# A change to a kernel

A Trainium2 kernel in raw Bass. Each change is traced through the code before it is run; then its result is given, and at the end why.

## The inputs

From the reference program:

~~~python
kernel_name = 'mk_gnn_preln_d4_gnn_r8_c51b7b'
~~~

The reference program's inputs, by name, type and shape:

~~~text
x: float32 [12500, 64]
src: int32 [400000]
dst: int32 [400000]
edge_attr_16: float32 [400000, 16]
edge_attr_64: float32 [400000, 64]
L0_gnn_W_l: float32 [64, 64]
L0_gnn_b_l: float32 [64]
L0_gnn_W_r: float32 [64, 64]
L0_gnn_b_r: float32 [64]
L0_gnn_W_e: float32 [16, 64]
L0_gnn_att: float32 [4, 16]
L0_gnn_bias: float32 [64]
L0_gnn_gamma: float32 [64]
L0_gnn_beta: float32 [64]
L1_gnn_W1: float32 [128, 64]
L1_gnn_b1: float32 [64]
L1_gnn_W2: float32 [64, 64]
L1_gnn_b2: float32 [64]
L2_gnn_W_att1: float32 [144, 144]
L2_gnn_b_att1: float32 [144]
L2_gnn_W_att2: float32 [1, 144]
L2_gnn_b_att2: float32 [1]
L2_gnn_W_lin: float32 [64, 64]
L2_gnn_b_lin: float32 [64]
L2_gnn_W_ih: float32 [192, 64]
L2_gnn_b_ih: float32 [192]
L2_gnn_W_hh: float32 [192, 64]
L2_gnn_b_hh: float32 [192]
L3_gnn_W1: float32 [64, 128]
L3_gnn_b1: float32 [128]
L3_gnn_ln_g: float32 [128]
L3_gnn_ln_b: float32 [128]
L3_gnn_W2: float32 [128, 64]
L3_gnn_b2: float32 [64]
L3_gnn_eps: float32 [1]
~~~

## The kernel

This version passes the check below. Parts that the changes do not touch are left out, as marked.

~~~python
from contextlib import ExitStack, contextmanager
import numpy as np
import concourse.bass as bass
from concourse import mybir
F32 = mybir.dt.float32
BF16 = mybir.dt.bfloat16
I32 = mybir.dt.int32
I16 = mybir.dt.int16
ALU = mybir.AluOpType
ACT = mybir.ActivationFunctionType
AX = mybir.AxisListType
P = 128
D = 64
DE = 16
T = 4
GE = T * P
SLOTS = 4
ATT = 2 * D + DE
# ... lines 19 to 22 left out
CB = 25
# ... lines 24 to 27 left out
LOW = 2.0 ** 99
# ... lines 29 to 31 left out
HEADS = 4
def at_least(eng, sem, value):
    if not isinstance(value, int) or value > 0:
        eng.wait_ge(sem, value)
def steps(eng, n, body, unroll=SLOTS, end=0, fill=None, filled=0):
# ... lines 37 to 53 left out
def before(g, k, r, by=1):
    return (g - by, (k - by) % SLOTS, r if k >= by else r - 1)
def after(g, k, r, unroll=SLOTS):
    return (g + 1, (k + 1) % unroll, r if k < unroll - 1 else r + 1)
def stage(f, lag, n, g, k, r, unroll=SLOTS):
    if not isinstance(g, int) or 0 <= g - lag < n:
        f(g - lag, (k - lag) % unroll, r + (k - lag) // unroll)
def pipeline(eng, n, body, late, unroll=SLOTS, fill=None, filled=0):
    steps(eng, n, body, unroll, end=1, fill=fill, filled=filled)
    for g in range(n, n + late):
        body(g, g % unroll, g // unroll)
# ... lines 65 to 74 left out
    def body(*at):
        for f, lag in stages:
            stage(f, lag, n, *at, unroll=2)
# ... lines 78 to 94 left out
    def body(j, u, i):
        for f, lag in stages:
            if not isinstance(j, int) or 0 <= j - lag < n:
                f(j - lag, (u - lag) % 2, i + (u - lag) // 2)
# ... lines 99 to 111 left out
def settle(eng):
    eng.nop(nofuse=True)
# ... lines 114 to 118 left out
ROWS = {}
for _name, _n in (("att", D), ("bias", D), ("gamma", D), ("beta", D), ("b2_l1", D), ("w_att2", ATT), ("b_att2", 1),
                  ("ln_g", 2 * D), ("ln_b", 2 * D), ("b2_l3", D), ("eps", 1)):
    ROWS[_name] = slice(ROWS["_end"] if ROWS else 0, (ROWS["_end"] if ROWS else 0) + _n)
    ROWS["_end"] = ROWS[_name].stop
def program(nc, x, src, dst, ea16, ea64, rowvec, wtab0, w_e, wtab1, w2, wtab2, watt_e, wgru, bgru, w1, w3, out):
    N, E = x.shape[0], src.shape[0]
    NBLK = -(-N // P)
    NB = NBLK + NBLK % 2
    assert E % (P * SORT_T) == 0 and NB < P and D == x.shape[1]
    NG = (E + NBLK * (GE - 1)) // GE
    NG = -(-NG // AHEAD) * AHEAD
    NT = (E + NBLK * (P - 1)) // P
    NT = -(-NT // (SLOTS * T)) * (SLOTS * T)
    EPP = E // P
    last_rows = N - P * (NBLK - 1)
    with ExitStack() as top:
        def dram(name, shape, dt=F32):
            return nc.dram_tensor(name, shape, dt).ap()
        def sb_in(ctx, name, shape, dt=F32):
            return ctx.enter_context(nc.sbuf_tensor(name, shape, dt))
        def ps_in(ctx, name, shape, dt=F32):
            return ctx.enter_context(nc.psum_tensor(name, shape, dt))
        held = []
        def sem_in(ctx, name):
            held.append(nc.alloc_semaphore(name))
            return held[-1]
# ... lines 146 to 172 left out
        identb = sb("identb", [P, P], BF16)
        iota_b = sb("iota_b", [P, P], BF16)
        pcol = sb("pcol", [P, 1])
        X = sb("X", [P, NB, D])
        H = sb("H", [P, NB, D])
        hw = H[:].rearrange("p b d -> p (b d)")
        blk = sb("blk", [P, NG], I32)
        rows = sb("rows", [P, ROWS["_end"]])
# ... lines 181 to 243 left out
        with phase() as ctx:
# ... lines 245 to 324 left out
            with nc.Block() as block:
# ... lines 326 to 389 left out
                def _(dve):
# ... lines 391 to 445 left out
                    for b in range(NB):
                        dve.wait_ge(s_pc[b % PIECES], 16 * (b // PIECES + 1))
                        at_least(dve, s_pu, b - 1)
                        dve.tensor_scalar(mask[:, b % 2, 0:SUB], piece[:, b % PIECES, :], node_id[:, b:b + 1], None, ALU.is_lt, ALU.add,
                                          accum_out=below_in[:, b:b + 1]).then_inc(s_pu, 1)
# ... lines 451 to 538 left out
                    lo, hi_, at0, ok, ok2, here, there = (cb[:, k:k + 1] for k in range(7))
# ... lines 540 to 598 left out
        ACC = sb("ACC", [P, NB + 1, HEADS * (D // HEADS + 1)])
        accw = ACC[:].rearrange("p b c -> p (b c)")
        Ein = lent(0, 2 * CB * D, F32).rearrange("p (k c d) -> p k c d", k=2, c=CB)
        G = lent(2 * CB * D, 3 * CB * D, F32).rearrange("p (k c d) -> p k c d", k=3, c=CB)
# ... lines 603 to 616 left out
        def in_place_of_h(ctx, *buffers):
# ... lines 618 to 661 left out
        def node_rows(layer, weights, gathered, kept, fold=False):
            NP = NB // 2
            with phase() as ctx:
# ... lines 665 to 674 left out
                with nc.Block() as block:
# ... lines 676 to 696 left out
                    def _(dve):
# ... lines 698 to 701 left out
                        def copy(j, k, r):
                            at_least(dve, s_t, j - 1)
                            settle(dve)
                            dve.tensor_copy(hb[:, k], H[:, bass.ds(j * 2, 2), :]).then_inc(s_hb, 1)
                        in_pairs(dve, NP, (copy, 0))
                    @block.tensor
                    def _(pe):
# ... lines 709 to 711 left out
                        def turn(j, k, r):
                            pe.wait_ge(s_hb, j + 1)
                            at_least(pe, s_hT, j - 1)
                            settle(pe)
                            for c in range(2):
                                mm = pe.transpose(ps_t[0:D, k, c * P:(c + 1) * P], hb[:, k, c, :], ident[:])
                            mm.then_inc(s_t, 1)
# ... lines 719 to 786 left out
        def target_attention():
            C = D // HEADS
            VC = C + 1
            F = HEADS * VC
            with phase() as ctx:
# ... lines 792 to 795 left out
                mo = sb_in(ctx, "t_mo", [P, 2, CB, HEADS])
# ... lines 797 to 806 left out
                ps_z = ps_in(ctx, "t_ps_z", [P, 5, 512])
# ... lines 808 to 821 left out
                att = rows[:, ROWS["att"]]
                def by_head(v, q):
                    return v[q].rearrange("p (h k c) -> p h k c", h=HEADS, k=VC)
                with nc.Block() as block:
# ... lines 826 to 849 left out
                        def body(*at):
                            stage(sources, -1, NCB, *at, unroll=COLS_U)
                            stage(loads, 0, NCB, *at, unroll=COLS_U)
                            stage(lambda *a: fill.load(sp, *a), 0, NCB, *at, unroll=COLS_U)
                            stage(stores, 2, NCB, *at, unroll=COLS_U)
# ... lines 855 to 862 left out
                        def body(g, k, r):
                            gathers(pool, G, tab0, idx, s_i, s_V, s_g, fill, g, k, r)
# ... lines 865 to 867 left out
                    def _(dve):
# ... lines 869 to 903 left out
                        def maxima(g, k, r):
# ... lines 905 to 934 left out
                        def body(*at):
                            stage(scores, 0, NCB, *at, unroll=COLS_U)
                            stage(maxima, 0, NCB, *at, unroll=COLS_U)
                            stage(spread, -1, NCB, *at, unroll=COLS_U)
                            stage(sums, 0, NCB, *at, unroll=COLS_U)
# ... lines 940 to 942 left out
                    def _(pe):
                        pe.wait_ge(s_w, 16 * 5)
                        def turn(g, k, r):
                            pe.wait_ge(s_a[k % 2], used(k, r, 2) * 16)
                            at_least(pe, s_eaT, g)
                            settle(pe)
                            for t in range(5):
                                mm = pe.transpose(ps_t[0:5 * DE, t * P:(t + 1) * P], eab[:, k % 2, t * 5:(t + 1) * 5, :], ident[:])
                            mm.then_inc(s_t, 1)
# ... lines 952 to 957 left out
                        def body(*at):
                            stage(turn, 0, NCB, *at, unroll=COLS_U)
                            stage(feature_rows, 0, NCB, *at, unroll=COLS_U)
                        by_columns(pe, NCB, body, 0)
                    @block.scalar
                    def _(act):
# ... lines 964 to 975 left out
                        def features(g, k, r):
                            act.wait_ge(s_t, g + 1)
                            at_least(act, s_z, g)
                            act.copy(eaT[:], ps_t[0:5 * DE, 0:5 * P]).then_inc(s_eaT, 1)
                        def weights(g, k, r):
                            act.wait_ge(s_dl, g + 1)
                            act.activation(by_head(V, k % 2)[:, :, C, 1:CW], dl[:], ACT.Exp).then_inc(s_p, 1)
                        def rescale(g, k, r):
# ... lines 984 to 994 left out
                        def body(*at):
                            stage(node_part, -1, NCB, *at, unroll=COLS_U)
                            stage(flags, -1, NCB, *at, unroll=COLS_U)
                            stage(features, -1, NCB, *at, unroll=COLS_U)
                            stage(weights, 0, NCB, *at, unroll=COLS_U)
                            stage(rescale, 0, NCB, *at, unroll=COLS_U)
                            stage(turned, 0, NCB, *at, unroll=COLS_U)
                            stage(lambda *a: fill.keys(act, *a), -2, NCB, *at, unroll=COLS_U)
# ... lines 1003 to 1083 left out
        def target_maximum():
# ... lines 1085 to 1087 left out
            with phase() as ctx:
# ... lines 1089 to 1099 left out
                ps_m = ps_in(ctx, "m_ps_m", [P, 2048])
# ... lines 1101 to 1110 left out
                with nc.Block() as block:
# ... lines 1112 to 1130 left out
                        def body(*at):
                            stage(sources, -1, NCB, *at, unroll=COLS_U)
                            stage(loads, 0, NCB, *at, unroll=COLS_U)
                            stage(lambda *a: fill.load(sp, *a), 0, NCB, *at, unroll=COLS_U)
                            stage(stores, 2, NCB, *at, unroll=COLS_U)
# ... lines 1136 to 1143 left out
                        def body(g, k, r):
                            gathers(pool, G, tab1, idx, s_i, s_z, s_g, fill, g, k, r)
# ... lines 1146 to 1178 left out
                        def body(*at):
                            stage(add, 0, NCB, *at, unroll=COLS_U)
                            stage(scan, 1, NCB, *at, unroll=COLS_U)
                            stage(spread, -1, NCB, *at, unroll=COLS_U)
# ... lines 1183 to 1185 left out
                    def _(pe):
                        pe.wait_ge(s_w, 32)
                        def turn(g, k, r, j):
                            at_least(pe, s_zT, g * NR2 + (j - 1))
                            settle(pe)
                            for i, pair in enumerate(rounds[j]):
                                n = 2 if 2 * pair + 1 < CB else 1
                                mm = pe.transpose(ps_t[0:n * D, j % 2, i * P:(i + 1) * P], zr[k % 2][:, 2 * pair:2 * pair + n, :], ident[:])
                            mm.then_inc(s_t, 1)
# ... lines 1195 to 1213 left out
                    def _(act):
                        def node_part(g, k, r):
# ... lines 1216 to 1219 left out
                            act.copy(Xv[q].rearrange("p (d c) -> p c d", c=CW)[:, 1:CW, :], Ein[:, q]).then_inc(s_xv, 1)
                        def flags(g, k, r):
# ... lines 1222 to 1225 left out
                            act.copy(Fl[q].rearrange("p (d c) -> p d c", c=CW)[:, :, 1:CW], bcast(flp[:, q], 1, D)).then_inc(s_F, 1)
# ... lines 1227 to 1231 left out
                        def copies(g, k, r):
                            for j in range(NR2):
# ... lines 1234 to 1237 left out
                                act.copy(zT[:, j % 2, 0:n], ps_t[:, j % 2, 0:n]).then_inc(s_zT, 1)
                        def messages(g, k, r):
# ... lines 1240 to 1243 left out
                            act.copy(Mv[q].rearrange("p (d c) -> p c d", c=CW)[:, 1:CW, :], ps_m[:, 0:CB * D].rearrange("p (c d) -> p c d", c=CB)).then_inc(s_mv, 1)
                        def turned(g, k, r):
# ... lines 1246 to 1249 left out
                            act.copy(So[:, q], Mv[q].rearrange("p (d c) -> p c d", c=CW)[:, 1:CW, :]).then_inc(s_So, 1)
# ... lines 1251 to 1258 left out
                        act.wait_ge(s_set, 4)
# ... lines 1260 to 1308 left out
        def node_tables(layer, weights, width, n_gather, table, fold=False):
# ... lines 1310 to 1312 left out
            with phase() as ctx:
# ... lines 1314 to 1324 left out
                with nc.Block() as block:
                    @block.sync
                    def _(sp):
                        sp.dma_start(w[:], weights).then_inc(s_w, 16)
# ... lines 1329 to 1339 left out
                    def _(dve):
                        dve.memset(hT[D:D + 1], 1.0).then_inc(s_one, 1)
                        if fold:
                            dve.wait_ge(s_w, 16)
                            dve.tensor_tensor(w[0:D, D:2 * D], w[0:D, D:2 * D], w[0:D, 0:D], ALU.subtract).then_inc(s_fold, 1)
                        def copy(j, k, r):
                            at_least(dve, s_t, j - 1)
                            settle(dve)
                            dve.tensor_copy(hb[:, k], H[:, bass.ds(j * 2, 2), :]).then_inc(s_hb, 1)
                        def keep(j, k, r):
# ... lines 1350 to 1352 left out
                            made = ps_w[:, k, :, n_gather:width]
# ... lines 1354 to 1357 left out
                            dve.tensor_tensor(rest[:], made, part[0], ALU.subtract).then_inc(s_r, 1)
# ... lines 1359 to 1363 left out
                            dve.tensor_tensor(part[2], rest[:], part[1], ALU.subtract).then_inc(s_pt, 1)
                        in_pairs(dve, NP, (copy, -2), (keep, 0))
                    @block.tensor
                    def _(pe):
# ... lines 1368 to 1370 left out
                        def turn(j, k, r):
                            pe.wait_ge(s_hb, j + 1)
                            at_least(pe, s_hT, j - 1)
                            settle(pe)
                            for c in range(2):
                                mm = pe.transpose(ps_t[0:D, k, c * P:(c + 1) * P], hb[:, k, c, :], ident[:])
                            mm.then_inc(s_t, 1)
                        def rows_of(j, k, r):
# ... lines 1379 to 1382 left out
                            for c in range(2):
                                mm = pe.matmul(ps_w[:, k, c, 0:width], hT[:, k, c, :], w[:], start=True, stop=True)
                            mm.then_inc(s_mm, 1)
                        in_pairs(pe, NP, (turn, -1), (rows_of, 0))
                    @block.scalar
                    def _(act):
                        def turned(j, k, r):
                            act.wait_ge(s_t, j + 1)
                            at_least(act, s_mm, j - 1)
                            act.copy(hT[0:D, k], ps_t[0:D, k, 0:2 * P].rearrange("d (c p) -> d c p", c=2)).then_inc(s_hT, 1)
                        def stage_rows(j, k, r):
                            act.wait_ge(s_mm, j + 1)
                            at_least(act, s_out[k], r * 16)
                            act.copy(staged[:, k], ps_w[:, k, :, 0:n_gather]).then_inc(s_st, 1)
# ... lines 1397 to 1400 left out
        def source_attention():
            U = AHEAD
            width, VC = ATT, D + 1
            GW = VC + DE
            PT = PT2
            att = rows[:, ROWS["w_att2"]]
            tpb = T // 2
            with phase() as ctx:
                def sbl(name, shape, dt=F32):
                    return sb_in(ctx, f"a_{name}", shape, dt)
# ... lines 1411 to 1417 stand in the diff
                ohN = sbl("ohN", [P, SLOTS, GE], BF16)
# ... lines 1419 to 1447 stand in the diff
                s_g = [sem_in(ctx, f"a_gathered{k}") for k in range(U)]
                def uses(k, r, slots=SLOTS):
                    return r * (U // slots) + (k // slots + 1)
                with nc.Block() as block:
                    @block.sync
                    def _(sp):
                        sp.wait_ge(s_wz, 1)
                        sp.dma_start(w[0:D, :], wtab2[0:D, 0:ATT]).then_inc(s_w, 16)
                        sp.dma_start(w[VC:GW, :], watt_e).then_inc(s_w, 16)
                        def edges(g, k, r):
# ... lines 1458 to 1462 left out
                            sp.dma_start(rs[:, k], rec[bass.ds(g * GE, GE), :].rearrange("(p t) c -> p t c", p=P)).then_inc(s_ld[k], 16)
                        def keys_out(g, k, r):
                            sp.wait_ge(s_lo, g + 1)
                            settle(sp)
                            sp.dma_start(keyc[bass.ds(g * GE, GE)].rearrange("(p t) -> p t", p=P), lo16[:, k]).then_inc(s_out[k], 16)
                        def keys_in(g, k, r):
# ... lines 1469 to 1471 left out
                            settle(sp)
                            sp.dma_start(row[:, k % 2], keyc[bass.ds(g * GE, GE)].partition_broadcast(P)).then_inc(s_row[k % 2], 16)
                        def body(*at):
                            stage(edges, 0, NG, *at, unroll=U)
                            stage(keys_out, 1, NG, *at, unroll=U)
                            stage(keys_in, 2, NG, *at, unroll=U)
# ... lines 1478 to 1484 stand in the diff
                            settle(pool)
                            for t in range(T):
                                pool.indirect_dma_start(G[:, k, t, 0:D], None, tab3,
                                                        bass.IndirectOffsetOnAxis(ap=rs[:, k, t, 1:2], axis=0)).then_inc(s_g[k], 16)
                        steps(pool, NG, body, unroll=U)
# ... lines 1490 to 1498 stand in the diff
                            at_least(dve, s_pen, g - SLOTS + 1)
# ... lines 1500 to 1563 stand in the diff
                        def turn(g, k, r):
                            pe.wait_ge(s_eac, g + 1)
                            pe.wait_ge(s_g[k], (r + 1) * (16 * T))
                            at_least(pe, s_gT, g)
                            settle(pe)
                            for t in range(T):
                                mm = pe.transpose(ps_t[0:GW, t * P:(t + 1) * P], G[:, k, t, :], ident[:])
# ... lines 1571 to 1622 stand in the diff
                            act.wait_ge(s_ld[k], (r + 1) * 16)
                            at_least(act, s_oh, g - U + 1)
                            settle(act)
                            act.copy(lo[:, k], rs[:, k, :, 0])
                            at_least(act, s_out[k], r * 16)
                            settle(act)
                            act.copy(lo16[:, k], rs[:, k, :, 0]).then_inc(s_lo, 1)
                        def features(g, k, r):
                            at_least(act, s_t, g - U + 1)
                            act.copy(G[:, k, :, VC:GW], ea_in[:, k]).then_inc(s_eac, 1)
                        def turned(g, k, r):
                            act.wait_ge(s_t, g + 1)
                            at_least(act, s_z, g - 1)
                            act.copy(gT[:, k % 2], ps_t[0:GW, :]).then_inc(s_gT, 1)
                        def penalty(g, k, r):
                            act.wait_ge(s_ohN, g + 1)
# ... lines 1639 to 1686 stand in the diff
                tab = lent(0, 2 * NT, I32).rearrange("p (o n) -> p o n", o=2)
                rs = sb_in(ctx, "g_rs", [P, SLOTS, T, REC], I32)
                ea = rs[:].bitcast(F32)[:, :, :, EA64:EA64 + D]
                G = sb_in(ctx, "g_G", [P, SLOTS, T, D])
                lo = sb_in(ctx, "g_lo", [P, T])
                oh = sb_in(ctx, "g_oh", [P, 2, T, P])
                z = sb_in(ctx, "g_z", [P, 2, T, D])
                zr = sb_in(ctx, "g_zr", [P, 2, T, D])
                ps_a = ps_in(ctx, "g_ps_a", [P, 2, T, P])
                ps_e = ps_in(ctx, "g_ps_e", [P, 2, 512])
                s_tab, s_lo, s_oh, s_e, s_z, s_zr, s_acc, s_done = (sem_in(ctx, "g_" + n) for n in (
                    "tables", "local_key", "onehot", "features_moved", "rows_added", "messages", "tile_sums", "tile_done"))
                s_ld = [sem_in(ctx, f"g_edges_landed{k}") for k in range(SLOTS)]
                s_g = [sem_in(ctx, f"g_gathered{k}") for k in range(SLOTS)]
                with nc.Block() as block:
                    @block.sync
                    def _(sp):
# ... lines 1704 to 1706 left out
                        def body(g, k, r):
                            at_least(sp, s_e, g - SLOTS + 1)
                            at_least(sp, s_lo, g - SLOTS + 1)
# ... lines 1710 to 1712 left out
                            for t in range(T // 2):
                                e = sp.value_load(tab[0:1, 1, bass.ds(g * T + t, 1)], min_val=0, max_val=(NG * T - 1) * P)
# ... lines 1715 to 1717 left out
                    def _(pool):
                        def body(g, k, r):
                            at_least(pool, s_z, g - SLOTS + 1)
                            pool.wait_ge(s_ld[k], (r + 1) * (16 * T))
                            settle(pool)
                            for t in range(T):
                                pool.indirect_dma_start(G[:, k, t, :], None, tab3,
                                                        bass.IndirectOffsetOnAxis(ap=rs[:, k, t, 1:2], axis=0)).then_inc(s_g[k], 16)
                        steps(pool, NGT, body)
                    @block.vector
                    def _(dve):
                        dve.wait_ge(s_tab, 32)
                        def group(g, k, r):
                            q = k % 2
                            dve.wait_ge(s_ld[k], (r + 1) * (16 * T))
                            at_least(dve, s_oh, g)
                            dve.tensor_copy(lo[:], rs[:, k, :, 0]).then_inc(s_lo, 1)
                            dve.wait_ge(s_lo, g + 1)
                            at_least(dve, s_acc, g - 1)
                            for t in range(T):
                                ins = dve.tensor_scalar(oh[:, q, t, :], iota_b[:], lo[:, t:t + 1], None, ALU.is_equal)
                            ins.then_inc(s_oh, 1)
# ... lines 1740 to 1742 left out
                            dve.tensor_tensor(z[:, q], ps_e[:, q, 0:T * D].rearrange("p (t d) -> p t d", t=T), G[:, k], ALU.add).then_inc(s_z, 1)
                        def keep(g, k, r):
                            for t in range(T):
                                blk_t = dve.value_load(tab[0:1, 0, bass.ds(g * T + t, 1)], min_val=0, max_val=NB)
                                acc = ACC[:, bass.ds(blk_t, 1), 0:D].rearrange("p a c -> p (a c)")
                                if t == 0:
                                    dve.wait_ge(s_acc, g + 1)
                                at_least(dve, s_done, g * T + t)
                                dve.tensor_tensor(acc, acc, ps_a[:, k % 2, t, 0:D], ALU.add).then_inc(s_done, 1)
                        def body(g, k, r):
                            group(g, k, r)
                            if not (isinstance(g, int) and g == 0):
                                keep(g - 1, (k - 1) % SLOTS, r if k else r - 1)
                        steps(dve, NGT, body)
                        keep(NGT - 1, SLOTS - 1, NGT // SLOTS - 1)
                    @block.scalar
                    def _(act):
                        act.wait_ge(s_tab, 32)
                        def upper_half(g, k, r):
                            at_least(act, s_e, g - SLOTS + 1)
# ... lines 1763 to 1769 left out
                        def features(g, k, r):
                            act.wait_ge(s_ld[k], (r + 1) * (16 * T))
                            at_least(act, s_z, g - 1)
                            settle(act)
                            act.copy(ps_e[:, k % 2, 0:T * D].rearrange("p (t d) -> p t d", t=T), ea[:, k]).then_inc(s_e, 1)
# ... lines 1775 to 1778 left out
                        def body(*at):
                            stage(features, -1, NGT, *at)
                            stage(relu, 0, NGT, *at)
                            stage(upper_half, -3, NGT, *at)
# ... lines 1783 to 1787 left out
                    def _(pe):
                        def body(g, k, r):
                            q = k % 2
                            pe.wait_ge(s_oh, g + 1)
# ... lines 1792 to 1795 left out
                            mm.then_inc(s_acc, 1)
                        steps(pe, NGT, body)
        def finish_gat():
            with phase() as ctx:
# ... lines 1800 to 1802 left out
                junk = sb_in(ctx, "b_junk", [P, P])
                epsc = sb_in(ctx, "b_eps", [P, 1])
                ps = ps_in(ctx, "b_ps", [P, 2, 512])
                s_v, s_sum, s_tot, s_std0, s_std, s_pre, s_gelu = (sem_in(ctx, "b_" + n) for n in (
# ... lines 1807 to 1809 left out
                acc = ACC[:, 0:NB, :].rearrange("p b (h c) -> p b h c", h=HEADS)
                C = D // HEADS
                with nc.Block() as block:
                    @block.vector
                    def _(dve):
# ... lines 1815 to 1822 left out
                        do(dve.tensor_tensor(O, O, bcast(rows[:, ROWS["bias"]], 1, NB), ALU.add))
# ... lines 1824 to 1826 left out
                        dve.tensor_reduce(small[:, 0], O.rearrange("p b d -> p d b"), AX.X, ALU.add).then_inc(s_sum, 1)
# ... lines 1828 to 1834 left out
                        dve.tensor_reduce(small[:, 2], Q.rearrange("p b d -> p d b"), AX.X, ALU.add).then_inc(s_sum, 1)
# ... lines 1836 to 1846 left out
                    def _(pe):
                        for i in range(2):
                            pe.wait_ge(s_sum, i + 1)
                            pe.matmul(ps[:, i, 0:D], ones[:], small[:, 2 * i], start=True, stop=True).then_inc(s_tot, 1)
                    @block.scalar
                    def _(act):
                        act.wait_ge(s_std0, 1)
                        act.activation(small[:, 0], small[:, 3], ACT.Sqrt, bias=epsc[:]).then_inc(s_std, 1)
                        act.wait_ge(s_pre, 1)
                        act.activation(Q, O, ACT.Gelu).then_inc(s_gelu, 1)
        def finish_gru():
            with phase() as ctx:
                w = sb_in(ctx, "r_w", [P, 5 * D])
                bias = sb_in(ctx, "r_bias", [2, 5 * D])
# ... lines 1861 to 1882 left out
                with nc.Block() as block:
# ... lines 1884 to 1898 left out
                    def _(dve):
# ... lines 1900 to 1926 left out
                        def copy(j, k, r):
                            at_least(dve, s_t, j - 1)
                            settle(dve)
                            dve.tensor_copy(hm[:, k, :, 0:D], at(H, j)).then_inc(s_cp, 1)
                            dve.tensor_copy(hm[:, k, :, D:2 * D], at(ACC, j)).then_inc(s_cp, 1)
# ... lines 1932 to 1937 left out
                        def blend(j, k, r):
# ... lines 1939 to 1950 left out
                            for c in range(2):
                                b = j * 2 + c
                                ins = dve.scalar_tensor_tensor(d[:, c], d[:, c], rd[:, 1, bass.ds(b, 1)], H[:, bass.ds(b, 1), :].rearrange("p a d -> p (a d)"),
# ... lines 1954 to 1960 left out
                    def _(pe):
# ... lines 1962 to 1967 left out
                        def turn(j, k, r):
                            pe.wait_ge(s_cp, j * 2 + 2)
                            at_least(pe, s_hmT, j - 1)
                            settle(pe)
                            for c in range(2):
                                mm = pe.transpose(ps_t[:, k, c * P:(c + 1) * P], hm[:, k, c, :], ident[:])
                            mm.then_inc(s_t, 1)
# ... lines 1975 to 1997 left out
        def finish_gine():
            DD = 2 * D
            with phase() as ctx:
# ... lines 2001 to 2015 left out
                with nc.Block() as block:
# ... lines 2017 to 2025 left out
                    def _(dve):
# ... lines 2027 to 2035 left out
                        def keep(j, k, r):
                            dve.wait_ge(s_mm, j + 1)
                            settle(dve)
                            dve.tensor_copy(room[:, bass.ds(j * 2, 2), 0:DD], ps_w[:, k]).then_inc(s_y, 1)
# ... lines 2040 to 2149 left out
def laid_out(i):
# ... lines 2151 to 2154 left out
    w1, att, hh = f("L1_gnn_W1"), f("L2_gnn_W_att1").T, f("L2_gnn_W_hh").T
# ... lines 2156 to 2189 left out
~~~

## The check

Each version is built for the chip and then run in the instruction-level simulator with its race detector on. The run must end, and the outputs must be finite and agree with the reference within bounds. A version can fail by a data race, a semaphore race, a deadlock, NaN or inf, wrong values, a read of memory that it has not written, or a refusal by the build. The simulator fills memory that was never written with NaN and refuses most reads of bytes that still belong to an earlier tile.

## Change 1, to the kernel above

~~~diff
--- before.py
+++ after.py
@@ -1411,7 +1411,12 @@
                 w = sbl("w_in", [GW, width])
                 rs = sbl("rs", [P, U, T, REC], I32)
                 ea_in = rs[:].bitcast(F32)[:, :, :, EA16:EA16 + DE]
-                G, oh = in_place_of_h(ctx, ("a_G", U, GW), ("a_oh", SLOTS, P))
+                taken = T * (U * GW + SLOTS * P)
+                assert taken + NG <= NB * D
+                G = hw[:, 0:T * U * GW].rearrange("p (k t c) -> p k t c", k=U, t=T)
+                oh = hw[:, T * U * GW:taken].rearrange("p (k t c) -> p k t c", k=SLOTS, t=T)
+                same = hw[:, taken:taken + NG]
+                less = sbl("less", [P, NG])
                 lo = sbl("lo", [P, U, T])
                 lo16 = sbl("lo16", [P, U, T], BF16)
                 row = sbl("row", [P, 2, GE], BF16)
@@ -1419,29 +1424,29 @@
                 pen = sbl("pen", [P, 2, GE], BF16)
                 gT = sbl("gT", [GW, 2, GE])
                 z = sbl("z", [P, T, width], BF16)
-                ss = sbl("ss", [P, T])
-                lg = sbl("lg", [P, T])
-                hi = sbl("hi", [P, T], BF16)
+                ss = sbl("ss", [P, 2, T])
+                lg = sbl("lg", [P, SLOTS, T])
+                hi = sbl("hi", [P, 2, T], BF16)
                 junk = sbl("junk", [P, GE], BF16)
-                mn = sbl("mn", [P, 1], BF16)
+                mn = sbl("mn", [P, 2], BF16)
                 mo = sbl("mo", [P, 2])
                 corr = sbl("corr", [P, SLOTS])
-                dd = sbl("dd", [P, T])
-                p = sbl("p", [P, T])
-                M = sbl("M", [P, NB + 1])
+                dd = sbl("dd", [P, 2, T])
+                p = sbl("p", [P, 2, T])
                 ps_t = ps_in(ctx, "a_ps_t", [P, GE])
-                ps_z = ps_in(ctx, "a_ps_z", [P, 2, 512])
-                ps_lb = ps_in(ctx, "a_ps_lb", [P, GE])
-                ps_m = ps_in(ctx, "a_ps_m", [P, 512])
-                ps_a = ps_in(ctx, "a_ps_a", [P, 2, 512])
-                zv = [ps_z[:, b, 0:tpb * width].rearrange("p (t c) -> p t c", t=tpb) for b in range(2)]
-                lbv = ps_lb[:].rearrange("n (p t) -> n t p", t=T)
+                ps_z = ps_in(ctx, "a_ps_z", [P, 2, 2, 512])
+                ps_lb = ps_in(ctx, "a_ps_lb", [P, 2, GE])
+                ps_s = ps_in(ctx, "a_ps_s", [P, 512])
+                ps_a = [ps_s[:, q * P:q * P + VC] for q in range(2)]
+                ps_m = [ps_s[:, (2 + q) * P:(2 + q) * P + T] for q in range(2)]
+                zv = [[ps_z[:, q, b, 0:tpb * width].rearrange("p (t c) -> p t c", t=tpb) for b in range(2)] for q in range(2)]
+                lbv = [ps_lb[:, q].rearrange("n (p t) -> n t p", t=T) for q in range(2)]
                 (s_w, s_wz, s_set, s_lo, s_eac, s_t, s_gT, s_ohN, s_pen, s_z, s_sum, s_hi, s_lg, s_lb, s_mn,
-                 s_mo, s_mb, s_corr, s_me, s_d0, s_d, s_p, s_oh, s_acc, s_done) = (sem_in(ctx, "a_" + n) for n in (
+                 s_mo, s_corr, s_me, s_d0, s_d, s_p, s_oh, s_acc, s_done, s_same) = (sem_in(ctx, "a_" + n) for n in (
                     "weights", "weights_zero", "maxima_and_ones_set", "local_keys", "ea_together", "inputs_turned", "inputs_ready", "onehot_nodes",
                     "penalty", "edge_rows", "score_sums", "score_high", "score", "scores_spread",
-                    "new_max", "old_max", "max_stored", "rescale", "edge_max", "score_less_max", "exponent", "weight", "onehot_weighted",
-                    "group_sums", "group_done"))
+                    "new_max", "old_max", "rescale", "edge_max", "score_less_max", "exponent", "weight", "onehot_weighted",
+                    "group_sums", "group_done", "same_block"))
                 s_ld = [sem_in(ctx, f"a_edges_landed{k}") for k in range(U)]
                 s_out = [sem_in(ctx, f"a_keys_stored{k}") for k in range(U)]
                 s_row = [sem_in(ctx, f"a_keys_spread{k}") for k in range(2)]
@@ -1478,7 +1483,7 @@
                         pipeline(sp, NG, body, 2, unroll=U)
                     @block.gpsimd
                     def _(pool):
-                        pool.wait_ge(s_set, 2)
+                        pool.wait_ge(s_set, 3)
                         def body(g, k, r):
                             pool.wait_ge(s_ld[k], (r + 1) * 16)
                             at_least(pool, s_acc, g - U + 1)
@@ -1490,9 +1495,13 @@
                     @block.vector
                     def _(dve):
                         dve.memset(w[:], 0.0).then_inc(s_wz, 1)
-                        dve.memset(M[:], -LOW).then_inc(s_set, 1)
+                        dve.memset(mo[:], -LOW).then_inc(s_set, 1)
                         dve.memset(G[:, :, :, D:VC], 1.0).then_inc(s_set, 1)
-                        dve.wait_ge(s_set, 2)
+                        dve.memset(same[:, 0:1], 0.0).then_inc(s_set, 1)
+                        dve.tensor_tensor(same[:, 1:NG], blk[:, 1:NG], blk[:, 0:NG - 1], ALU.is_equal).then_inc(s_same, 1)
+                        dve.wait_ge(s_set, 3)
+                        dve.wait_ge(s_same, 1)
+                        dve.tensor_scalar(less[:], same, LOW, -LOW, ALU.mult, ALU.add).then_inc(s_same, 1)
                         def onehots(g, k, r):
                             dve.wait_ge(s_row[k % 2], uses(k, r, 2) * 16)
                             at_least(dve, s_me, g - SLOTS + 1)
@@ -1500,64 +1509,60 @@
                             settle(dve)
                             dve.tensor_scalar(ohN[:, k % SLOTS], row[:, k % 2], pcol[:], None, ALU.is_equal).then_inc(s_ohN, 1)
                         def scores(g, k, r):
+                            q = k % 2
                             dve.wait_ge(s_z, g + 1)
                             at_least(dve, s_sum, g * 2)
-                            at_least(dve, s_lg, g)
-                            at_least(dve, s_hi, g)
+                            at_least(dve, s_lg, g - 1)
+                            at_least(dve, s_hi, g - 1)
                             settle(dve)
                             for t in range(T):
-                                ins = dve.scalar_tensor_tensor(z[:, t, :], zv[t // tpb][:, t % tpb, :], 0.0, att, ALU.max, ALU.mult, accum_out=ss[:, t:t + 1])
+                                ins = dve.scalar_tensor_tensor(z[:, t, :], zv[q][t // tpb][:, t % tpb, :], 0.0, att, ALU.max, ALU.mult,
+                                                               accum_out=ss[:, q, t:t + 1])
                                 if t % tpb == tpb - 1:
                                     ins.then_inc(s_sum, 1)
                         def weighted(g, k, r):
                             dve.wait_ge(s_p, g + 1)
                             at_least(dve, s_acc, g - SLOTS + 1)
                             for t in range(T):
-                                ins = dve.tensor_scalar(oh[:, k % SLOTS, t, :], iota_b[:], lo[:, k, t:t + 1], p[:, t:t + 1], ALU.is_equal, ALU.mult)
+                                ins = dve.tensor_scalar(oh[:, k % SLOTS, t, :], iota_b[:], lo[:, k, t:t + 1], p[:, k % 2, t:t + 1], ALU.is_equal, ALU.mult)
                             ins.then_inc(s_oh, 1)
-                        def block_of(g):
-                            return dve.value_load(blk[0:1, bass.ds(g, 1)], min_val=0, max_val=NB)
-                        def maxima(g, k, r, b):
+                        def maxima(g, k, r):
+                            q = k % 2
                             dve.wait_ge(s_lb, g + 1)
                             dve.wait_ge(s_pen, g + 1)
                             dve.wait_ge(s_mo, g + 1)
-                            at_least(dve, s_mb, g)
-                            at_least(dve, s_me, g)
+                            at_least(dve, s_me, g - 1)
+                            at_least(dve, s_corr, g - 1)
+                            at_least(dve, s_mn, g)
                             settle(dve)
-                            dve.tensor_tensor_reduce(junk[:], ps_lb[:], pen[:, k % 2], 1.0, mo[:, k % 2:k % 2 + 1], ALU.add, ALU.max, mn[:]).then_inc(s_mn, 1)
+                            dve.tensor_tensor_reduce(junk[:], ps_lb[:, q], pen[:, q], 1.0, mo[:, q:q + 1], ALU.add, ALU.max, mn[:, q:q + 1]).then_inc(s_mn, 1)
                         def exponents(g, k, r):
+                            q = k % 2
                             dve.wait_ge(s_me, g + 1)
                             dve.wait_ge(s_lg, g + 1)
-                            at_least(dve, s_p, g)
+                            at_least(dve, s_p, g - 1)
                             settle(dve)
-                            dve.tensor_tensor(dd[:], lg[:], ps_m[:, 0:T], ALU.subtract).then_inc(s_d0, 1)
+                            dve.tensor_tensor(dd[:, q], lg[:, k % SLOTS], ps_m[q], ALU.subtract).then_inc(s_d0, 1)
                             dve.wait_ge(s_d0, g + 1)
-                            dve.tensor_scalar(dd[:], dd[:], 70.0, None, ALU.min).then_inc(s_d, 1)
-                        def keep(g, k, r, b):
+                            dve.tensor_scalar(dd[:, q], dd[:, q], 70.0, None, ALU.min).then_inc(s_d, 1)
+                        def keep(g, k, r):
+                            b = dve.value_load(blk[0:1, bass.ds(g, 1)], min_val=0, max_val=NB)
                             acc = ACC[:, bass.ds(b, 1), 0:VC].rearrange("p a c -> p (a c)")
                             dve.wait_ge(s_corr, g + 1)
                             dve.wait_ge(s_acc, g + 1)
                             at_least(dve, s_done, g)
                             settle(dve)
-                            dve.scalar_tensor_tensor(acc, acc, corr[:, k % SLOTS:k % SLOTS + 1], ps_a[:, k % 2, 0:VC], ALU.mult, ALU.add).then_inc(s_done, 1)
-                        blocks = [None] * U
-                        def body(g, k, r):
-                            at = (g, k, r)
+                            dve.scalar_tensor_tensor(acc, acc, corr[:, k % SLOTS:k % SLOTS + 1], ps_a[k % 2], ALU.mult, ALU.add).then_inc(s_done, 1)
+                        def body(*at):
                             stage(scores, 0, NG, *at, unroll=U)
-                            stage(weighted, 1, NG, *at, unroll=U)
+                            stage(maxima, 1, NG, *at, unroll=U)
+                            stage(exponents, 2, NG, *at, unroll=U)
                             stage(onehots, -2, NG, *at, unroll=U)
-                            older = None
-                            if not isinstance(g, int) or g >= 2:
-                                older = blocks[k - 2] if k >= 2 else block_of(g - 2)
-                            if not isinstance(g, int) or g < NG:
-                                blocks[k] = block_of(g)
-                                maxima(g, k, r, blocks[k])
-                            if older is not None:
-                                keep(g - 2, (k - 2) % U, r + (k - 2) // U, older)
-                            stage(exponents, 0, NG, *at, unroll=U)
+                            stage(keep, 4, NG, *at, unroll=U)
+                            stage(weighted, 2, NG, *at, unroll=U)
                         onehots(0, 0, 0)
                         onehots(1, 1, 0)
-                        pipeline(dve, NG, body, 2, unroll=U)
+                        pipeline(dve, NG, body, 4, unroll=U)
                     @block.tensor
                     def _(pe):
                         pe.wait_ge(s_w, 32)
@@ -1571,52 +1576,54 @@
                             mm.then_inc(s_t, 1)
                         def feature_rows(g, k, r):
                             pe.wait_ge(s_gT, g + 1)
-                            for b in range(2):
-                                at_least(pe, s_sum, g * 2 - 1 + b)
-                                for t in range(b * tpb, (b + 1) * tpb):
-                                    pe.matmul(zv[b][:, t % tpb, :], gT[:, k % 2, t * P:(t + 1) * P], w[:], start=(t % tpb == 0), stop=False)
+                            at_least(pe, s_sum, (g - 1) * 2)
+                            settle(pe)
+                            for t in range(T):
+                                pe.matmul(zv[k % 2][t // tpb][:, t % tpb, :], gT[:, k % 2, t * P:(t + 1) * P], w[:], start=(t % tpb == 0), stop=False)
                         def key_rows(g, k, r):
                             blk_g = pe.value_load(blk[0:1, bass.ds(g, 1)], min_val=0, max_val=NB)
                             pe.wait_ge(s_ohN, g + 1)
                             for t in range(T):
                                 for i in range(3):
-                                    mm = pe.matmul(zv[t // tpb][:, t % tpb, :], ohN[:, k % SLOTS].rearrange("n (p t) -> n t p", t=T)[:, t, :],
+                                    mm = pe.matmul(zv[k % 2][t // tpb][:, t % tpb, :], ohN[:, k % SLOTS].rearrange("n (p t) -> n t p", t=T)[:, t, :],
                                                    PT[:, bass.ds(blk_g, 1), i, 0:width].rearrange("p a c -> p (a c)"),
                                                    start=False, stop=(i == 2 and t % tpb == tpb - 1))
                             mm.then_inc(s_z, 1)
                         def spread(g, k, r):
                             pe.wait_ge(s_hi, g + 1)
-                            at_least(pe, s_mn, g)
+                            at_least(pe, s_mn, g - 1)
+                            settle(pe)
                             for t in range(T):
-                                mm = pe.matmul(lbv[:, t, :], hi[:, t:t + 1].broadcast_to([P, P]), identb[:], start=True, stop=True)
+                                mm = pe.matmul(lbv[k % 2][:, t, :], hi[:, k % 2, t:t + 1].broadcast_to([P, P]), identb[:], start=True, stop=True)
                             mm.then_inc(s_lb, 1)
                         def edge_maxima(g, k, r):
                             pe.wait_ge(s_mn, g + 1)
-                            at_least(pe, s_d0, g)
+                            at_least(pe, s_d0, g - 1)
+                            settle(pe)
                             for t in range(T):
-                                mm = pe.matmul(ps_m[:, t:t + 1], ohN[:, k % SLOTS].rearrange("n (p t) -> n t p", t=T)[:, t, :], mn[:],
+                                mm = pe.matmul(ps_m[k % 2][:, t:t + 1], ohN[:, k % SLOTS].rearrange("n (p t) -> n t p", t=T)[:, t, :], mn[:, k % 2:k % 2 + 1],
                                                start=True, stop=True)
                             mm.then_inc(s_me, 1)
                         def node_sums(g, k, r):
                             pe.wait_ge(s_oh, g + 1)
                             at_least(pe, s_done, g - 1)
+                            settle(pe)
                             for t in range(T):
-                                mm = pe.matmul(ps_a[:, k % 2, 0:VC], oh[:, k % SLOTS, t, :], G[:, k, t, 0:VC],
+                                mm = pe.matmul(ps_a[k % 2], oh[:, k % SLOTS, t, :], G[:, k, t, 0:VC],
                                                start=(t == 0), stop=(t == T - 1))
                             mm.then_inc(s_acc, 1)
                         def body(*at):
                             stage(feature_rows, -1, NG, *at, unroll=U)
                             stage(spread, 0, NG, *at, unroll=U)
+                            stage(edge_maxima, 1, NG, *at, unroll=U)
+                            stage(node_sums, 3, NG, *at, unroll=U)
                             stage(key_rows, -1, NG, *at, unroll=U)
-                            stage(edge_maxima, 0, NG, *at, unroll=U)
-                            stage(node_sums, 1, NG, *at, unroll=U)
-                            stage(turn, -3, NG, *at, unroll=U)
+                            stage(turn, -2, NG, *at, unroll=U)
                         turn(0, 0, 0)
+                        turn(1, 1, 0)
                         feature_rows(0, 0, 0)
                         key_rows(0, 0, 0)
-                        turn(1, 1, 0)
-                        turn(2, 2, 0)
-                        pipeline(pe, NG, body, 1, unroll=U)
+                        pipeline(pe, NG, body, 3, unroll=U)
                     @block.scalar
                     def _(act):
                         def local_keys(g, k, r):
@@ -1639,48 +1646,43 @@
                             at_least(act, s_mn, g - 1)
                             act.activation(pen[:, k % 2], ohN[:, k % SLOTS], ACT.Copy, bias=-LOW, scale=LOW).then_inc(s_pen, 1)
                         def high_part(g, k, r):
+                            q = k % 2
                             act.wait_ge(s_sum, g * 2 + 2)
-                            at_least(act, s_lb, g)
-                            act.activation(hi[:], ss[:], ACT.Identity, bias=rows[:, ROWS["b_att2"]]).then_inc(s_hi, 1)
-                            at_least(act, s_d0, g)
-                            act.activation(lg[:], ss[:], ACT.Identity, bias=rows[:, ROWS["b_att2"]]).then_inc(s_lg, 1)
+                            at_least(act, s_lb, g - 1)
+                            act.activation(hi[:, q], ss[:, q], ACT.Identity, bias=rows[:, ROWS["b_att2"]]).then_inc(s_hi, 1)
+                            at_least(act, s_d0, g - SLOTS + 1)
+                            act.activation(lg[:, k % SLOTS], ss[:, q], ACT.Identity, bias=rows[:, ROWS["b_att2"]]).then_inc(s_lg, 1)
                         def rescale(g, k, r):
+                            q = k % 2
                             act.wait_ge(s_mn, g + 1)
                             at_least(act, s_done, g - SLOTS + 1)
                             settle(act)
-                            act.activation(corr[:, k % SLOTS:k % SLOTS + 1], mn[:], ACT.Exp, bias=mo[:, k % 2:k % 2 + 1], scale=-1.0).then_inc(s_corr, 1)
-                            act.copy(M[:, bass.ds(block_of(g), 1)], mn[:]).then_inc(s_mb, 1)
+                            act.activation(corr[:, k % SLOTS:k % SLOTS + 1], mn[:, q:q + 1], ACT.Exp, bias=mo[:, q:q + 1], scale=-1.0).then_inc(s_corr, 1)
                             if not is_group(g, NG - 1):
-                                act.wait_ge(s_mb, g + 1)
-                                old_maximum(*after(g, k, r, U))
-                        def block_of(g):
-                            return act.value_load(blk[0:1, bass.ds(g, 1)], min_val=0, max_val=NB)
-                        def old_maximum(g, k, r):
-                            at_least(act, s_corr, g - 1)
-                            act.copy(mo[:, k % 2:k % 2 + 1], M[:, bass.ds(block_of(g), 1)]).then_inc(s_mo, 1)
+                                at_least(act, s_corr, g)
+                                act.activation(mo[:, 1 - q:2 - q], mn[:, q:q + 1], ACT.Identity, bias=less[:, bass.ds(g + 1, 1)],
+                                               scale=same[:, bass.ds(g + 1, 1)]).then_inc(s_mo, 1)
                         def weights(g, k, r):
                             act.wait_ge(s_d, g + 1)
-                            at_least(act, s_oh, g)
-                            act.activation(p[:], dd[:], ACT.Exp).then_inc(s_p, 1)
+                            at_least(act, s_oh, g - 1)
+                            act.activation(p[:, k % 2], dd[:, k % 2], ACT.Exp).then_inc(s_p, 1)
                         def body(*at):
                             stage(high_part, 0, NG, *at, unroll=U)
+                            stage(rescale, 1, NG, *at, unroll=U)
+                            stage(weights, 2, NG, *at, unroll=U)
                             stage(turned, -2, NG, *at, unroll=U)
+                            stage(penalty, 0, NG, *at, unroll=U)
                             stage(local_keys, -5, NG, *at, unroll=U)
                             stage(features, -5, NG, *at, unroll=U)
-                            stage(penalty, -1, NG, *at, unroll=U)
-                            stage(rescale, 0, NG, *at, unroll=U)
-                            stage(weights, 0, NG, *at, unroll=U)
-                        act.wait_ge(s_set, 2)
-                        old_maximum(0, 0, 0)
+                        act.wait_ge(s_set, 3)
+                        act.wait_ge(s_same, 2)
+                        act.copy(mo[:, 0:1], mo[:, 0:1]).then_inc(s_mo, 1)
                         for g in range(5):
                             local_keys(g, g, 0)
-                            if g < 4:
-                                features(g, g, 0)
+                            features(g, g, 0)
                         for g in range(2):
                             turned(g, g, 0)
-                        penalty(0, 0, 0)
-                        features(4, 4, 0)
-                        pipeline(act, NG, body, 0, unroll=U)
+                        pipeline(act, NG, body, 2, unroll=U)
         def segment_sum():
             NGT = NT // T
             with phase() as ctx:
~~~

### Trace

1. The hunks, all in `source_attention`.
- Hunk 1: `G`, `oh` and a new `same` become views of `hw`. New SBUF `less` [P, NG].
- Hunk 2: `ss`, `hi`, `mn`, `dd`, `p` get 2 slots and `lg` gets 4. `M` and `s_mb` go, `s_same` comes. `ps_z` is [P,2,2,512], `ps_lb` is [P,2,GE], and `ps_a`, `ps_m` become slices of one `ps_s` [P,512].
- Hunk 3: Pool waits for `s_set` 3.
- Hunk 4: DVE sets `mo`, `same`, `less`.
- Hunk 5: DVE stages slotted. Lags: scores 0, maxima 1, exponents 2, onehots -2, keep 4, weighted 2.
- Hunk 6: PE lags: feature_rows -1, spread 0, edge_maxima 1, node_sums 3, key_rows -1, turn -2. New prologue.
- Hunk 7: ACT derives `mo` from `mn`, `same`, `less`. Lags: high_part 0, rescale 1, weights 2, turned -2, penalty 0. New prologue.

2. PSUM space, at 2 KiB a bank: `ps_t` 512 fp32 = 1, `ps_z` 4, `ps_lb` 2, `ps_s` 1. The total is 8 banks, exactly 16384 bytes a partition, so it fits. Each `zv[q][b]` holds 2 × 144 = 288 columns, inside one bank. In `ps_s`: `ps_a[0]` is columns 0:65, `ps_a[1]` 128:193, `ps_m[0]` 256:260, `ps_m[1]` 384:388. The columns are disjoint, the bank is one, and all four span 128 partitions.

3. `hw` views. GW = 65 + 16 = 81, `taken` = 4·(81U + 512). U = `AHEAD`, to a multiple of which NG is rounded, gets its value in a left-out line, so the assert cannot be evaluated. `same` starts at `taken`, clear of `G` and `oh`.

4. DVE setup. `s_set` gets three increments (`mo`, the ones column of `G`, `same[:, 0:1]`); Pool, DVE and ACT wait for 3. `less` is written after `dve.wait_ge(s_set, 3)` and `dve.wait_ge(s_same, 1)`, which order both writes of `same`. ACT reads `same` and `less` behind `act.wait_ge(s_same, 2)`. The `is_equal` reads two SBUF inputs that both start at partition 0. With `same` = 1, `less` = 0 and `mo` = `mn`; with `same` = 0, `mo` = -2^99, which is finite. This equals the old `M` lookup provided the groups of a block are consecutive; the lines that fill `blk` are left out.

5. Do the prologues hang? PE runs `turn(0)`, then `turn(1)`, which needs `s_gT` ≥ 1 and `s_eac` ≥ 2. ACT runs `local_keys` and `features` for g = 0..4, then `turned(0)`, `turned(1)`. `features(4)` waits `at_least(act, s_t, g - U + 1)`: nothing for U ≥ 5. The passing code already ran `local_keys(4, 4, 0)` with k = 4 indexing `s_ld[k]`, a list of U entries, so U ≥ 5. `turned(0)` needs `s_t` ≥ 1 and `turned(1)` needs `s_t` ≥ 2, both given in that order. `feature_rows(0)` has `s_gT` ≥ 1. The prologue completes.

6. Do the loops hang? PE trip 0: `feature_rows(1)` (`s_gT` ≥ 2, held), `spread(0)` (`s_hi` ≥ 1, after DVE `scores(0)`), `key_rows(1)`, `turn(2)`. ACT trip 0: `high_part(0)`, `turned(2)` (`s_t` ≥ 3, from that PE trip), `penalty(0)`. DVE trip 1: `scores(1)`, `maxima(0)` with `s_lb`, `s_pen`, `s_mo` ≥ 1 all held. PE trip 1: `edge_maxima(0)` needs `s_mn` ≥ 1, given. DVE trip g: `onehots(g+2)` waits `s_me` ≥ g-1, and `exponents(g-2)` just before waited for the same value. `weighted(g-2)` waits `s_p` ≥ g-1 from ACT `weights(g-2)`, which follows `rescale(g-1)`, met by `maxima(g-1)` earlier in the DVE trip. PE `node_sums(g-3)` needs `s_done` ≥ g-4, from `keep(g-5)` in DVE trip g-1. The tails 4, 3, 2 equal the largest lags. No cycle appears in the printed waits.

7. SBUF slots. `mn[:, q]` is rewritten by `maxima(g)`; its readers for g-2 are `edge_maxima` (`s_me` ≥ g-1), the `corr` activation (`s_corr` ≥ g-1) and the `mo` activation of `rescale(g-2)`, covered by `s_mo` ≥ g+1. `rescale(g)` writes `mo[:, 1-q]`, last read by `maxima(g-1)` (`s_mn` ≥ g+1) and by `corr(g-1)` (`at_least(act, s_corr, g)`). `lg[:, k % 4]` waits `s_d0` ≥ g-3, the reader of g-4. `p` waits `s_oh` ≥ g-1, `dd` waits `s_p` ≥ g-1, `hi` waits `s_lb` ≥ g-1. Each is the previous user of its slot. The self-copy of `mo[:, 0:1]` follows the `s_set` wait, and `maxima(0)` waits on it.

8. `ps_z` and `ps_lb`. `feature_rows(g)` waits `s_sum` ≥ 2(g-1), the count after `scores(g-2)`, last reader of banks q. `spread(g)` waits `s_mn` ≥ g-1, likewise. The q slots are separate banks, so these pairs stay apart.

9. Accumulation bits in `ps_s`. The four matmuls of `node_sums` are issued together, with no other `start=True` between them, and matmuls complete in program order. A later `edge_maxima` start clears bits only, not data, so the sums survive.

10. Does anything keep PE and DVE apart on the `ps_s` bank? The Trainium skill, page "PSUM — Partial Sum Buffer", states that two engines on one bank and quadrant collide even at disjoint columns, and that guards must go by bank. PE writes this bank in `edge_maxima` and `node_sums`; DVE reads it in `exponents` and `keep`.
- DVE trip 2: `exponents(0)` reads `ps_m[0]` after `s_me` ≥ 1, then increments `s_d0`.
- PE trip 2: `edge_maxima(1)` writes `ps_m[1]`. It waits `s_mn` ≥ 2 and `at_least(pe, s_d0, 0)`, which emits nothing.
- `s_mn` reaches 2 at `maxima(1)`, the stage directly before `exponents(0)` in DVE trip 2. PE's earlier waits in the trip (`s_sum` ≥ 4 for `feature_rows(3)`, `s_hi` ≥ 3) trace back to `scores(2)` at the latest, also before `exponents(0)`.
- `exponents(0)` waits only for `s_me` ≥ 1, not 2.

So the same increment releases the PE write, and DVE goes straight on to its read of the bank. Neither is ordered after the other.

11. Middle and last trips. At trip 10, `edge_maxima(9)` waits `s_d0` ≥ 8, i.e. `exponents(7)`, while `exponents(8)` runs beside it. `node_sums(7)` writes `ps_a[1]` after `s_done` ≥ 6, i.e. `keep(5)`, while `keep(6)` reads `ps_a[0]` in the same DVE trip. At the end `node_sums(NG-1)` is unordered with `keep(NG-2)`. In the passing code the two `ps_a` slots had a bank each, and `ps_m` was guarded by `s_d0` ≥ g.

12. Weighing. Space fits, the printed waits form no cycle, and the byte-level reuse of every slot closes. The bank sharing in `ps_s` has no ordering on any schedule, first at trip 2 and then on every trip. The assert of step 3 and the order of `blk` remain unevaluated and rank below it. The forecast is a PSUM bank conflict between PE's write of `ps_m[1]` and DVE's read of `ps_m[0]`, reported as a data race.

Verdict before the run: it fails with a data race (chance of passing: 15 in 100).

### Result

The version failed with a data race.

~~~text
PsumBankConflict: PSUM bank conflict (core 0): PE WRITE(a_ps_s) and the earlier DVE READ(a_ps_s) both use PSUM bank 7, partitions 0-31, and nothing orders them: the earlier instruction is DVE instruction #3701 and engine PE is only synchronized with DVE instructions through #3700.
Prior Instruction I-19421 : DVE TensorTensor out=[dt.float32@a_dd_set:[[8, 128], [1, 4]]] in=[dt.float32@a_lg_set:[[16, 128], [1, 4]], dt.float32@a_ps_s_set+256:[[512, 128], [1, 4]]] op=AluOpType.subtract  update:S[a_score_less_max]++1
Current Instruction I-20980 :  PE Matmult out=[dt.float32@a_ps_s_set+384:[[512, 128], [1, 1]]] in=[dt.bfloat16@a_mn_set+1:[[2, 128], [1, 1]], dt.bfloat16@a_ohN_set+512:[[2048, 128], [4, 128]]] start_tensor_calc=True stop_tensor_calc=True tile_size=(128, 128) tile_position=(0, 0) 
~~~

## Trying a fix

Step 10 found this fault. The PE write at `a_ps_s` column 384 is `ps_m[1]`; DVE #3701, reading column 256, is `exponents`. Steps 11's `keep` and `node_sums` share bank 7. All banks are taken, so waits must alternate writes and reads both ways, including the tail.

~~~diff
--- before.py
+++ after.py
@@ -1541,4 +1541,5 @@
                             dve.wait_ge(s_me, g + 1)
                             dve.wait_ge(s_lg, g + 1)
+                            at_least(dve, s_acc, g - 1)
                             at_least(dve, s_p, g - 1)
                             settle(dve)
@@ -1597,4 +1598,7 @@
                                 mm = pe.matmul(lbv[k % 2][:, t, :], hi[:, k % 2, t:t + 1].broadcast_to([P, P]), identb[:], start=True, stop=True)
                             mm.then_inc(s_lb, 1)
+                        def bank_read(g, k, r):
+                            pe.wait_ge(s_d0, g + 1)
+                            at_least(pe, s_done, g - 1)
                         def edge_maxima(g, k, r):
                             pe.wait_ge(s_mn, g + 1)
@@ -1607,5 +1611,5 @@
                         def node_sums(g, k, r):
                             pe.wait_ge(s_oh, g + 1)
-                            at_least(pe, s_done, g - 1)
+                            at_least(pe, s_done, g)
                             settle(pe)
                             for t in range(T):
@@ -1616,4 +1620,5 @@
                             stage(feature_rows, -1, NG, *at, unroll=U)
                             stage(spread, 0, NG, *at, unroll=U)
+                            stage(bank_read, 2, NG, *at, unroll=U)
                             stage(edge_maxima, 1, NG, *at, unroll=U)
                             stage(node_sums, 3, NG, *at, unroll=U)
~~~

In PE trip g, both writes now follow `exponents(g-2)` and `keep(g-4)`; the next `exponents` waits for `s_acc` as well as `s_me`. DVE trip g needs only PE trip g-1, so the new waits should not deadlock. In the tail, `bank_read(NG-1)` covers the last `exponents`, and `node_sums(NG-1)` waits for `keep(NG-2)`. The remaining risk is a second fault in the changed `mo` chain or left-out lines, which looks smaller. Chance of passing: 82 in 100.

The patched version passed the check.

The run confirms that bank 7 now passes with `ps_s` and all double slots kept; it was not run on a chip. The patch cures the fault but gives up the overlap of PE writes and DVE reads within that bank. "waits must alternate" holds only while every slot stays: giving back one slot of `ps_lb` would free a bank. No run tested `at_least(pe, s_done, g)` or the `s_acc` wait alone.

## Why change 1 failed

The rule comes from the Trainium skill, page "PSUM — Partial Sum Buffer": two engines on one bank and quadrant collide even at disjoint columns. The fault is real on a chip: an overlap raises `PSUM_COLLISION` and the reads mostly return wrong data. Before the change, `ps_m` had its own bank behind `at_least(pe, s_d0, g)`, and the two `ps_a` slots had a bank each.

The trace in hindsight. The forecast was right, and step 10 decided it.

The second pair, `node_sums` against `keep` in step 11, was not reported, since the run stopped earlier. The patched version orders it with `bank_read` and, in the last PE trip, where `bank_read` no longer runs, with `at_least(pe, s_done, g)`. The `s_acc` wait in `exponents` belongs to another pair: it puts that read after an earlier `node_sums`.

Steps 3 and 4 rested on left-out lines for U, to a multiple of which NG is rounded, and for `blk`; step 5 inferred U ≥ 5. The failing version reached the simulator, so the assert of step 3 held and the 8 banks of step 2 fit. The patched version ran to the end with outputs within bounds, which bears out the `mo` chain of step 4 for the check's inputs.

To carry over. When a change packs several PSUM slots into one bank, check each engine's reads and writes against every other engine's in the same bank and quadrant, whatever the columns. A wait for the slot's own last user is enough only when the slots lie in different banks or quadrants; slots that share a bank and quadrant need waits that keep the engines apart on the whole of it.
